# A change to a kernel

A Trainium2 kernel in raw Bass. Each change is traced through the code before it is run; then its result is given, and at the end why.

## The inputs

The reference program's inputs, by name, type and shape:

~~~text
x: float32 [3125, 128]
src: int32 [53125]
dst: int32 [53125]
edge_attr_128: float32 [53125, 128]
L0_gnn_W_fs: float32 [128, 64]
L0_gnn_b_fs: float32 [64]
L0_gnn_W_gn: float32 [128, 128]
L0_gnn_b_gn: float32 [128]
L0_gnn_W_gin: float32 [64, 128]
L0_gnn_b_gin: float32 [128]
L1_gnn_u: float32 [16, 128]
L1_gnn_W1: float32 [128, 512]
L1_gnn_b1: float32 [128]
L1_gnn_W2: float32 [128, 384]
L1_gnn_b2: float32 [128]
~~~

## The kernel

This version passes the check below. Parts that the changes do not touch are left out, as marked.

~~~python
import concourse.bass as bass
from concourse import mybir
from contextlib import ExitStack
N_NODES, N_EDGES, F, FE = 3125, 53125, 128, 64
P = 128
NT = -(-N_NODES // P)
NPAD = NT * P
TG = 4
GROUPS = [range(t, min(t + TG, NT)) for t in range(0, NT, TG)]
NG = len(GROUPS)
AHEAD = 2
LAG = 3
CH = 512
TPC = CH // P
RING = 4
RING2 = 8
NCH = -(-N_EDGES // (CH * RING2)) * RING2
EPAD = NCH * CH
HALF = EPAD // 2
NCH1 = NCH // 2
EC = EPAD // P
TPG = TPC - 1
NSPLIT = 3
QUARTERS = [range(NT * n // RING, NT * (n + 1) // RING) for n in range(RING)]
NHOT = NCH // RING - 1
HC = EC // NCH1
PAIR = 2
XTRA = NCH1 // RING - 1
XK = 1
XJ = TPG - 1
EPS = 1e-5
DST_PAD = NPAD
WARM_UP = (36, 24)
MID = 2048
SKIP = 1 << 17
def gnn_program(nc, x, src1, src_hot1, src2, src_hot2, dst, edge_t, w_fs, b_fs, w_gn, b_gn, w_gin, b_gin, u, w1_t, b1,
                w2_t, b2, out):
    fp32, bf16, i32, u8 = mybir.dt.float32, mybir.dt.bfloat16, mybir.dt.int32, mybir.dt.uint8
    fp16 = mybir.dt.float16
    ALU = mybir.AluOpType
    ACT = mybir.ActivationFunctionType
    with ExitStack() as ctx:
        def sb(name, shape, dt=fp32):
            return ctx.enter_context(nc.sbuf_tensor(name, shape, dt))
        def sem(name):
            return ctx.enter_context(nc.semaphore(name))
        def sems(name, n):
            return [sem(f"{name}{i}") for i in range(n)]
        p_tab = nc.dram_tensor("p_tab", (NPAD, FE), fp32).ap()
        b_tab = nc.dram_tensor("b_tab", (NPAD, F), fp32).ap()
        same_dram = nc.dram_tensor("same_dram", (1, EPAD), u8).ap()
        max_rows = nc.dram_tensor("max_rows", (HALF, 2 * FE), fp32).ap()
        seed_rows = nc.dram_tensor("seed_rows", (EPAD, F), fp32).ap()
        sum_rows = nc.dram_tensor("sum_rows", (EPAD, F), fp32).ap()
# ... lines 55 to 86 left out
        res = agg2_t[:, 1, :, :, :]
        node_wide = agg2_t[:, :, :, :, :].rearrange("p a k t e -> p (a k t e)").bitcast(fp16)[:, 0:NT * P]
        node_wide = node_wide.rearrange("p (t e) -> p t e", t=NT)
        agg2_t = agg2_t[:, 0, :, :, :]
# ... lines 91 to 105 left out
        sizes = [2 * NT * NSPLIT * FE, 2 * 2 * NT * 2 * P, 4 * NT * FE, 2 * NT * P]
        ends = [sum(sizes[:n + 1]) for n in range(len(sizes))]
        parts, hot_src, rest, hot_x = (same2[:, e - n:e].bitcast(dt)
                                       for e, n, dt in zip(ends, sizes, (bf16, bf16, fp32, bf16)))
        hot_x = hot_x.rearrange("p (t e) -> p t e", t=NT)
        parts = parts.rearrange("p (t c) -> p t c", t=NT)
        hot_src = hot_src.rearrange("p (k t h e) -> p k t h e", k=2, t=NT, h=2)
        rest = rest.rearrange("p (t f) -> p t f", t=NT)
        src_i = sb("src_i", [P, NCH1, 2], i32)
        src_m = sb("src_m", [P, 2, 2], fp16)
        row_parts = sb("row_parts", [P, 2, NSPLIT, 2, FE], bf16)
        row_parts2 = row_parts[:, 0, :, :, :].rearrange("p s h f -> p s (h f)")
        src_x = sb("src_x", [P, XTRA], i32)
        src_mx = sb("src_mx", [P, 1], fp16)
        src_wx = sb("src_wx", [P, P], fp16)
        x_low = sb("x_low", [P, FE])
        src_i2 = sb("src_i2", [P, NHOT], i32)
        src_m2 = sb("src_m2", [P, 1], fp16)
        hot_lo = sb("hot_lo", [P, 2, HC // PAIR, P, PAIR], bf16)
        hot_hi = sb("hot_hi", [P, 2, HC // PAIR, NT, PAIR], bf16)
        ones = sb("ones", [P, P])
        upto = sb("upto", [P, NT])
        before = sb("before", [P, NT])
        seg_begin = sb("seg_begin", [P, NT])
        seg_end = sb("seg_end", [P, NT])
        seg_count = sb("seg_count", [P, NT])
        empty = sb("empty", [P, NT])
# ... lines 133 to 144 left out
        rows = sb("rows", [P, RING2, TPC, F])
        edges = sb("edges", [P, RING, CH])
        dst_now, dst_before, dst_hi_i, dst_lo_i = (edges[:, k, 0:EC].bitcast(i32) for k in range(RING))
        seeds = sb("seeds", [P, RING, TPC, F])
        zeros = seeds[:, 0:2, :, :].rearrange("p k r f -> p (k r f)")
        fill = sb("fill", [P, 2, CH])
        msg = sb("msg", [P, 2, CH])
        scan = sb("scan", [P, 2, CH])
        back = sb("back", [P, RING, CH])
        ps = [ctx.enter_context(nc.psum_tensor(f"ps{i}", [P, 2 * CH], fp32)) for i in range(4)]
        bank = [ps[i // 2][:, (i % 2) * CH:(i % 2 + 1) * CH] for i in range(8)]
        hist = bank[4][:, 0:NT]
        seg_ps = bank[4][:, P:P + 2 * NT]
        row_psx = bank[7][:, 0:NSPLIT * FE]
        src_psx = bank[6][:, P:P + P // 2].bitcast(fp16)
        bias_ps = bank[5][:, 0:2 * F]
        src_ps2 = bank[6][:, 0:P // 2].bitcast(fp16)
        row_ps2 = bank[7][:, 0:NSPLIT * F]
        row_ps = bank[5][:, 0:2 * NSPLIT * FE]
        src_ps = bank[6][:, 0:P].bitcast(fp16).rearrange("p (h e) -> p h e", h=2)
        x_loaded = sems("x_loaded", NG)
        w0_loaded = sem("w0_loaded")
        w12_loaded = sem("w12_loaded")
        dst_loaded = sem("dst_loaded")
        mid_loaded = sem("mid_loaded")
# ... lines 170 to 201 left out
        node_wide_ready = sem("node_wide_ready")
        idents_ready = sem("idents_ready")
        src_loaded = sem("src_loaded")
        hi_made = sem("hi_made")
        rest_made = sem("rest_made")
        mid_made = sem("mid_made")
        parts_ready = sem("parts_ready")
        staged = sem("staged")
        spread = sem("spread")
        hot_src_ready = sem("hot_src_ready")
        row_made = sem("row_made")
        staged_x = sem("staged_x")
        copied_x = sem("copied_x")
        hotx_ready = sem("hotx_ready")
        quarterx_done = sem("quarterx_done")
        x_half = sem("x_half")
        x_summed = sem("x_summed")
        row_split = sem("row_split")
        b_hi_made = sem("b_hi_made")
        b_rest_made = sem("b_rest_made")
        b_mid_made = sem("b_mid_made")
        b_parts_ready = sem("b_parts_ready")
        staged2 = sem("staged2")
        spread2 = sem("spread2")
        hot2_ready = sem("hot2_ready")
# ... lines 227 to 275 left out
        def gathers1(k, n):
            return (2 * TPG - 1) * n + 1 if k == XK else 2 * TPG * n
        def gathers2(k):
            return (TPC - 1, int(k == 0)) if k % RING == 0 else (TPC, 0)
        @block.sync
        def _(sp):
            x_v = x.rearrange("(t p) f -> p t f", p=P)
            def load_row(to, row, done):
                sp.dma_start(to, row.unsqueeze(0).to_broadcast([P, to.shape[-1]])).then_inc(done, 16)
            for q, g in enumerate(GROUPS):
                sp.dma_start(xs[:, g.start:g.stop, :], x_v[:, g.start:g.stop, :]).then_inc(x_loaded[q], 16)
# ... lines 287 to 300 left out
            def feed1(i, k):
                g = RING * i + k
                if not isinstance(i, int):
                    sp.wait_ge(got1[k], 16 * gathers1(k, i))
                sp.dma_start(pick[:, k, 0:2 * TPG], src1[bass.ds(g, 1), :, :].rearrange("o p c -> (o p) c")
                             ).then_inc(pick1_loaded[k], 16)
            def zero1(i, k):
                g = RING * i + k
                sp.dma_start(seed_blocks[bass.ds(g, 1), :, :].rearrange("o p c -> (o p) c"), zeros[:, :]
                             ).then_inc(zeroed, 16)
# ... lines 311 to 315 left out
            for q, g in enumerate(GROUPS):
                sp.wait_ge(p_relued, q + 1)
                sp.dma_start(p_v[:, g.start:g.stop, :], p_out[:, g.start:g.stop, :]).then_inc(p_stored, 16)
            sp.dma_start(mid_i[:, :], dst[0:1, HALF:HALF + 1].to_broadcast([P, 1])).then_inc(mid_loaded, 16)
            load_row(bias_g2[:, 0, :], b_gn, w12_loaded)
            load_row(bias_g2[:, 1, :], b_gin, w12_loaded)
# ... lines 322 to 339 left out
            for k in range(RING):
                sp.wait_ge(stored1[k], 16 * (NCH1 // RING))
            sp.dma_start(carry[:, :], max_rows[HALF - 1:HALF, 0:FE].to_broadcast([P, FE])).then_inc(carry_loaded, 16)
            b_v = b_tab.rearrange("(t p) f -> p t f", p=P)
            sp.wait_ge(row_made, NCH1)
            sp.wait_ge(quarterx_done, RING * XTRA)
            piece = EPAD // NG // P * P
            for q, g in enumerate(GROUPS):
                e0, e1 = q * piece, (q + 1) * piece if q + 1 < NG else EPAD
                sp.wait_ge(agg_got[q], 16 * len(g))
                sp.dma_start(same2[:, e0:e1], same_dram[0:1, e0:e1].to_broadcast([P, e1 - e0])).then_inc(same2_loaded, 16)
                sp.wait_ge(b_ready, q + 1)
                sp.dma_start(b_v[:, g.start:g.stop, :], ab[:, g.start:g.stop, F:2 * F]).then_inc(b_stored, 16)
            seed_chunks = seed_rows.rearrange("(c p r) f -> c p (r f)", p=P, r=TPC)
            def pick2(i, k):
                c = RING2 * i + k
                if not isinstance(i, int):
                    each, more = gathers2(k)
                    sp.wait_ge(got2[k], 16 * (each * i + more))
                elif k < RING:
                    sp.wait_ge(got1[k], 16 * gathers1(k, NCH1 // RING))
                sp.dma_start(pick[:, k, 0:TPC], src2[bass.ds(c, 1), :, :].rearrange("o p c -> (o p) c")
                             ).then_inc(pick2_loaded[k], 16)
# ... lines 363 to 452 left out
            def gather2(i, k):
                c = RING2 * i + k
                pool.wait_ge(pick2_loaded[k], 16 * i + 16)
                if not isinstance(i, int):
                    pool.wait_ge(summed, c - RING2 + 1)
                pool.sem_inc(turn, 1)
                each, more = gathers2(k)
                for j in range(each + more if isinstance(i, int) else each):
                    nc.gpsimd.indirect_dma_start(
                        out=rows[:, k, j, :], out_offset=None, in_=b_tab[:, :],
                        in_offset=bass.IndirectOffsetOnAxis(ap=pick[:, k, j:j + 1], axis=0),
                    ).then_inc(got2[k], 16)
# ... lines 465 to 478 left out
        def _(act):
            def norm_std(q, phase):
                n, g = phase * NG + q, GROUPS[q]
                act.wait_ge(var_done, n + 1)
                nc.scalar.activation(std[:, g.start:g.stop], mv[:, g.start:g.stop, 1], ACT.Sqrt,
                                     bias=eps[:, 0:1]).then_inc(std_done, 1)
            def relu_ht(q, phase):
                n, g = phase * NG + q, GROUPS[q]
                act.wait_ge(ht_made, n + 1)
                nc.scalar.activation(ht[:, g.start:g.stop, :].rearrange("p t f -> p (t f)"),
                                     bank[n % 2][:, 0:len(g) * P], ACT.Relu).then_inc(ht_ready, 1)
            act.wait_ge(dve_consts, 1)
            nc.scalar.activation(std[:, 0:1], eps[:, 0:1], ACT.Sqrt).then_inc(act_warm, 1)
# ... lines 492 to 506 left out
            def store1(i, k):
                g = RING * i + k
                act.wait_ge(back1, g + 1)
                if not (isinstance(i, int) and i == 0):
                    act.wait_ge(stored1[k], 16 * i)
                nc.scalar.copy(back[:, k, :], bank[2 + k % 2]).then_inc(copied1, 1)
                act.wait_ge(copied1, g + 1)
                act.dma_start(max_chunks[bass.ds(g, 1), :, :].rearrange("o p c -> (o p) c"), back[:, k, :]
                              ).then_inc(stored1[k], 16)
            def split_row(i, k):
                g = RING * i + k
                act.wait_ge(row_made, g + 1)
                if not (isinstance(i, int) and g < 2):
                    act.wait_ge(rows_t, g - 1)
                nc.scalar.copy(row_parts[:, k % 2, :, :, :],
                               row_ps.rearrange("p (h s f) -> p s h f", h=2, s=NSPLIT)).then_inc(row_split, 1)
# ... lines 523 to 534 left out
            def copy_agg1(q):
                m = len(GROUPS[q])
                act.wait_ge(agg1_turned, q + 1)
                if q >= 2:
                    act.wait_ge(gin_done, q - 1)
                nc.scalar.copy(agg1_t[:, q % 2, 0:m, :].rearrange("p t f -> p (t f)"), bank[2][0:FE, 0:m * P]
                               ).then_inc(agg1_t_ready, 1)
# ... lines 542 to 544 left out
            for q, g in enumerate(GROUPS):
# ... lines 546 to 549 left out
                nc.scalar.copy(ab[:, g.start:g.stop, F:2 * F],
                               bank[6][:, 0:len(g) * F].rearrange("p (t f) -> p t f", f=F)).then_inc(b_ready, 1)
                if q + AHEAD < NG:
                    norm_std(q + AHEAD, 1)
            sum_chunks = sum_rows.rearrange("(c p r) f -> c p (r f)", p=P, r=TPC)
            def relu2(i, k):
                c = RING2 * i + k
                act.wait_ge(pre_ready, c + 1)
                nc.scalar.activation(msg[:, k % 2, :], msg[:, k % 2, :], ACT.Relu).then_inc(relued, 1)
            def store2(i, k):
                c, k4 = RING2 * i + k, k % RING
                act.wait_ge(back2, c + 1)
                if not (isinstance(i, int) and c < RING):
                    act.wait_ge(stored2[k4], 32 * i + 16 * (k // RING))
                nc.scalar.copy(back[:, k4, :], bank[4 + k % 2]).then_inc(copied2, 1)
                act.wait_ge(copied2, c + 1)
                act.dma_start(sum_chunks[bass.ds(c, 1), :, :].rearrange("o p c -> (o p) c"), back[:, k4, :]
                              ).then_inc(stored2[k4], 16)
            def split_row2(i, k):
                pe_rows = 2 * i + k // RING
                act.wait_ge(quarter_done, RING * (pe_rows + 1))
                if not (isinstance(i, int) and i == 0):
                    act.wait_ge(summed, RING * pe_rows + 1)
                nc.scalar.copy(row_parts2.rearrange("p s f -> p (s f)"), row_ps2).then_inc(row2_split, 1)
            def finish2(i, k, last=False):
                if k % RING == RING - 1 and not (last and k >= RING):
                    split_row2(i, k)
                relu2(i, k)
                if not (isinstance(i, int) and i == 0 and k == 0):
                    store2(i if k else i - 1, (k - 1) % RING2)
# ... lines 580 to 583 left out
            for q, g in enumerate(GROUPS):
                act.wait_ge(b_rest_made, q + 1)
                nc.scalar.copy(b_parts[:, g.start:g.stop, F:2 * F], h[:, q % 2, 0:len(g), :]).then_inc(b_mid_made, 1)
            for k in range(RING2):
                finish2(0, k)
# ... lines 589 to 602 left out
        def _(dve):
# ... lines 604 to 606 left out
            dve.wait_ge(iota_ready, 1)
            nc.vector.tensor_scalar(node_m[:, :], node_i[:, :], MID, None, ALU.subtract).then_inc(node_m_ready, 1)
            def norm_stats(q, phase):
                n, g = phase * NG + q, GROUPS[q]
                for t in g:
                    last = nc.vector.bn_stats(stats[:, t, :], xs[:, t, :])
                last.then_inc(stats_done, 1)
                dve.wait_ge(stats_done, n + 1)
                for t in g:
                    last = nc.vector.bn_aggr(mv[:, t, :], stats[:, t, :])
                last.then_inc(var_done, 1)
            def norm_scale(q, phase):
                n, g = phase * NG + q, GROUPS[q]
                g0, g1 = g.start, g.stop
                dve.wait_ge(std_done, n + 1)
                nc.vector.reciprocal(rstd[:, g0:g1], std[:, g0:g1]).then_inc(rstd_done, 1)
                dve.wait_ge(rstd_done, n + 1)
                nc.vector.scalar_tensor_tensor(out=shift[:, g0:g1], in0=mv[:, g0:g1, 0], scalar=-1.0,
                                               in1=rstd[:, g0:g1], op0=ALU.mult, op1=ALU.mult
                                               ).then_inc(norm_ready, 1)
            def make_p(q):
                g = GROUPS[q]
                m = len(g)
                dve.wait_ge(p_made, q + 1)
                nc.vector.tensor_tensor(p_out[:, g.start:g.stop, :],
                                        bank[2 + q % LAG][:, 0:m * FE].rearrange("p (t f) -> p t f", f=FE),
                                        bias_p[:, :].unsqueeze(1).to_broadcast([P, m, FE]), ALU.add).then_inc(p_pre, 1)
                dve.wait_ge(p_pre, q + 1)
                nc.vector.tensor_scalar_max(p_out[:, g.start:g.stop, :], p_out[:, g.start:g.stop, :], 0.0
                                            ).then_inc(p_relued, 1)
# ... lines 637 to 659 left out
            nc.vector.tensor_copy(ident_h[:, :], ident[:, :]).then_inc(idents_ready, 1)
            def stage(i, k):
                g = RING * i + k
                if not (isinstance(i, int) and g < 2):
                    dve.wait_ge(spread, g - 1)
                nc.vector.tensor_scalar(src_m[:, k % 2, :], src_i[:, bass.ds(g, 1), :].rearrange("p o h -> p (o h)"),
                                        MID, None, ALU.subtract).then_inc(staged, 1)
            def hots(i, k):
                g = RING * i + k
                dve.wait_ge(spread, g + 1)
                if not (isinstance(i, int) and g < 2):
                    dve.wait_ge(row_made, g - 1)
                nc.vector.tensor_tensor(hot_src[:, k % 2, :, :, :],
                                        src_ps.unsqueeze(1).to_broadcast([P, NT, 2, P]),
                                        node_wide[:, :, :].unsqueeze(2).to_broadcast([P, NT, 2, P]), ALU.is_equal
                                        ).then_inc(hot_src_ready, 1)
            def stage_x(n):
                if not (isinstance(n, int) and n == 0):
                    dve.wait_ge(spread, RING * n - 2)
                nc.vector.tensor_scalar(src_mx[:, :], src_x[:, bass.ds(n, 1)], MID, None, ALU.subtract
                                        ).then_inc(staged_x, 1)
            def copy_x(n):
                dve.wait_ge(spread, RING * n + 2 if not (isinstance(n, int) and n == 0) else 1)
                if not (isinstance(n, int) and n == 0):
                    dve.wait_ge(hotx_ready, RING * n)
                nc.vector.tensor_copy(src_wx[:, :], src_psx).then_inc(copied_x, 1)
            def hots_x(n, k):
                g = QUARTERS[k]
                dve.wait_ge(copied_x, n + 1)
                if not (isinstance(n, int) and n == 0):
                    dve.wait_ge(quarterx_done, RING * (n - 1) + k + 1)
                nc.vector.tensor_tensor(hot_x[:, g.start:g.stop, :],
                                        src_wx[:, :].unsqueeze(1).to_broadcast([P, len(g), P]),
                                        node_wide[:, g.start:g.stop, :], ALU.is_equal).then_inc(hotx_ready, 1)
            def add_x(n):
                dve.wait_ge(quarterx_done, RING * (n + 1))
                nc.vector.tensor_copy(x_low[:, :], row_psx[:, 2 * FE:]).then_inc(x_half, 1)
                dve.wait_ge(x_half, 2 * n + 1)
                nc.vector.tensor_tensor(x_low[:, :], row_psx[:, FE:2 * FE], x_low[:, :], ALU.add).then_inc(x_half, 1)
                dve.wait_ge(x_half, 2 * n + 2)
                dve.wait_ge(rows_t, RING * n + XK + 1)
                nc.vector.tensor_tensor(rows[:, XK, XJ, FE:], row_psx[:, 0:FE], x_low[:, :], ALU.add
                                        ).then_inc(x_summed, 1)
            dve.wait_ge(src_loaded, 48)
            stage(0, 0)
            stage(0, 1)
            stage_x(0)
            dve.wait_ge(node_wide_ready, 1)
            hots(0, 0)
            copy_x(0)
            dve.wait_ge(hi_made, 1)
            nc.vector.tensor_tensor(rest[:, :, :], p_out[:, :, :], parts[:, :, 0:FE], ALU.subtract).then_inc(rest_made, 1)
            for q, g in enumerate(GROUPS):
                dve.wait_ge(g_made, q + 1)
                dve.wait_ge(h_ready, q + 1)
                nc.vector.tensor_tensor(xs[:, g.start:g.stop, :], xs[:, g.start:g.stop, :],
                                        bank[q % 2][:, 0:len(g) * F].rearrange("p (t f) -> p t f", f=F), ALU.add
                                        ).then_inc(x0_added, 1)
                if q == NG // 2:
                    dve.wait_ge(mid_made, 1)
                    nc.vector.tensor_tensor(parts[:, :, 2 * FE:], rest[:, :, :], parts[:, :, FE:2 * FE], ALU.subtract
                                            ).then_inc(parts_ready, 1)
            nc.vector.tensor_scalar(dst_hi_i[:, :], dst_now[:, :], 7, None, ALU.arith_shift_right)
            nc.vector.tensor_scalar(dst_lo_i[:, :], dst_now[:, :], P - 1, None, ALU.bitwise_and).then_inc(split_dst, 1)
            dve.wait_ge(split_dst, 1)
            nc.vector.tensor_copy(dst_hi[:, :], dst_hi_i[:, :])
            nc.vector.tensor_copy(dst_lo[:, :], dst_lo_i[:, :])
            dve.wait_ge(iota_ready, 1)
            nc.vector.tensor_copy(iota_bf[:, :, :], iota_i[:, :].unsqueeze(2).to_broadcast([P, P, PAIR]))
            nc.vector.tensor_copy(node_f[:, :], node_i[:, :])
            dve.wait_ge(mid_loaded, 16)
            nc.vector.tensor_copy(mid_f[:, :], mid_i[:, :]).then_inc(split_dst, 1)
            dve.wait_ge(split_dst, 2)
            nc.vector.tensor_scalar(is_mid[:, :], node_f[:, :], mid_f[:, 0:1], None, ALU.is_equal)
            dve.wait_ge(w12_loaded, 16 * 8)
            nc.vector.tensor_copy(u0_wide[:, :], u0[:, 0:1].to_broadcast([P, P])).then_inc(u0_ready, 1)
            nc.vector.tensor_tensor(bias_g[:, :], bias_g2[:, 0, :], bias_g2[:, 1, :], ALU.add).then_inc(bias_ready, 1)
            dve.wait_ge(bias_made, 1)
            nc.vector.tensor_tensor(bias_a[:, :], bias_ps[:, 0:F], bias_12[:, 0, :], ALU.add)
            nc.vector.tensor_tensor(bias_y[:, :], bias_ps[:, F:], bias_12[:, 1, :], ALU.add).then_inc(bias_ready, 1)
            def scan1(i, k):
                g = RING * i + k
                peeled = isinstance(i, int) and i == 0
                if not peeled or k >= 2:
                    dve.wait_ge(hist_added, g - 1)
                sets = HC // PAIR
                nc.vector.tensor_tensor(hot_hi[:, k % 2, :, :, :],
                                        dst_hi[:, bass.ds(HC * g, HC)].rearrange("p (s o c) -> p s o c", s=sets, o=1)
                                        .to_broadcast([P, sets, NT, PAIR]),
                                        iota_bf[:, 0:NT, :].unsqueeze(1).to_broadcast([P, sets, NT, PAIR]),
                                        ALU.is_equal)
                nc.vector.tensor_tensor(hot_lo[:, k % 2, :, :, :],
                                        dst_lo[:, bass.ds(HC * g, HC)].rearrange("p (s o c) -> p s o c", s=sets, o=1)
                                        .to_broadcast([P, sets, P, PAIR]),
                                        iota_bf[:, :, :].unsqueeze(1).to_broadcast([P, sets, P, PAIR]),
                                        ALU.is_equal).then_inc(hot_ready, 1)
                if not peeled or k > 0:
                    dve.wait_ge(scanned1, g)
                if not peeled or k >= 2:
                    dve.wait_ge(back1, g - 1)
                dve.wait_ge(rows_t, g + 1)
                nc.vector.tensor_tensor_scan(scan[:, k % 2, :], same1[:, bass.ds(CH * g, CH)], bank[k % 2],
                                             scan[:, (k + 1) % 2, CH - 1:CH], ALU.mult, ALU.max
                                             ).then_inc(scanned1, 1)
            dve.wait_ge(same1_loaded, 32)
            stage(0, 2)
            hots(0, 1)
            hots_x(0, 0)
            stage(0, 3)
            def work1(i, k, builds=True, ahead=True):
                scan1(i, k)
                if k == 0 and not (isinstance(i, int) and i == 0):
                    add_x(i - 1)
                if ahead or k + 2 < RING:
                    hots(i + (k + 2) // RING, (k + 2) % RING)
                if k == RING - 1 and builds and ahead:
                    copy_x(i + 1)
                if (builds and ahead) or (ahead and k + 1 < RING):
                    hots_x(i + (k + 1) // RING, (k + 1) % RING)
                if k == 1 and builds and ahead:
                    stage_x(i + 1)
                if ahead:
                    stage(i + 1, k)
            for k in range(RING):
                work1(0, k)
            with dve.Fori(1, NCH1 // RING - 2) as i:
                for k in range(RING):
                    work1(i, k)
            for k in range(RING):
                work1(NCH1 // RING - 2, k, builds=False)
            for k in range(RING):
                work1(NCH1 // RING - 1, k, builds=False, ahead=False)
            step = [0]
            def link(ins):
                step[0] += 1
                ins.then_inc(seg_step, 1)
                dve.wait_ge(seg_step, step[0])
            dve.wait_ge(hist_done, 1)
            link(nc.vector.tensor_copy(seg_count[:, :], hist))
            dve.wait_ge(seg_moved, 1)
            link(nc.vector.tensor_tensor_scan(upto[:, :], zeros_bf[:, 0:NT], seg_ps[:, NT:], 0.0, ALU.add, ALU.add))
            link(nc.vector.tensor_tensor(before[:, :], upto[:, :], seg_ps[:, NT:], ALU.subtract))
            link(nc.vector.tensor_tensor(seg_begin[:, :], before[:, :], seg_ps[:, 0:NT], ALU.add))
            link(nc.vector.tensor_tensor(seg_end[:, :], seg_begin[:, :], seg_count[:, :], ALU.add))
            nc.vector.tensor_scalar(empty[:, :], seg_count[:, :], 0.0, None, ALU.is_equal)
            nc.vector.tensor_scalar(filled[:, :], seg_count[:, :], 0.0, None, ALU.is_gt)
            link(nc.vector.tensor_scalar(last_f[:, :], seg_end[:, :], -1.0, 0.0, ALU.add, ALU.max))
            link(nc.vector.tensor_scalar(upper[:, :], last_f[:, :], float(HALF), float(1 - EPAD), ALU.is_ge, ALU.mult))
            link(nc.vector.scalar_tensor_tensor(out=max_at_f[:, :], in0=last_f[:, :], scalar=2.0, in1=upper[:, :],
# ... lines 809 to 815 left out
            dve.wait_ge(carry_loaded, 16)
            link(nc.vector.tensor_tensor(carried[:, :, :], carry[:, :].unsqueeze(1).to_broadcast([P, NT, FE]),
                                         is_mid[:, :].unsqueeze(2).to_broadcast([P, NT, FE]), ALU.mult))
            dve.wait_ge(bias_ready, 2)
            dve.wait_ge(x0_added, NG)
            nc.vector.tensor_tensor(xs[:, :, :], xs[:, :, :], bias_g[:, :].unsqueeze(1).to_broadcast([P, NT, F]),
                                    ALU.add).then_inc(bias_ready, 1)
            nstep = [0]
            def nlink(ins):
                nstep[0] += 1
                ins.then_inc(node_step, 1)
                dve.wait_ge(node_step, nstep[0])
            def clean_agg1(q):
                g0, g1 = GROUPS[q].start, GROUPS[q].stop
                dve.wait_ge(agg_got[q], 16 * (g1 - g0))
                nlink(nc.vector.tensor_tensor(agg1[:, g0:g1, :], agg1[:, g0:g1, :],
                                              filled[:, g0:g1].unsqueeze(2).to_broadcast([P, g1 - g0, FE]), ALU.mult))
                nc.vector.tensor_tensor(agg1[:, g0:g1, :], agg1[:, g0:g1, :], carried[:, g0:g1, :], ALU.max
                                        ).then_inc(agg1_ready, 1)
            def add_gin(q):
                g0, g1 = GROUPS[q].start, GROUPS[q].stop
                dve.wait_ge(gin_done, q + 1)
                nc.vector.tensor_tensor(xs[:, g0:g1, :], xs[:, g0:g1, :],
                                        bank[3][:, 0:(g1 - g0) * F].rearrange("p (t f) -> p t f", f=F), ALU.add
                                        ).then_inc(x1_ready, 1)
                dve.wait_ge(x1_ready, q + 1)
            def norm(q):
                n = NG + q
                norm_scale(q, 1)
                dve.wait_ge(norm_ready, n + 1)
                dve.wait_ge(ht_made, n - 1)
                for j, t in enumerate(GROUPS[q]):
                    last = nc.vector.tensor_scalar(h[:, n % 2, j, :], xs[:, t, :], rstd[:, t:t + 1], shift[:, t:t + 1],
                                                   ALU.mult, ALU.add)
                last.then_inc(h_ready, 1)
# ... lines 851 to 870 left out
            def fill2(i, k):
                c = RING2 * i + k
                peeled = isinstance(i, int) and i == 0
                dve.wait_ge(seeds_t, c + 1)
                if not peeled or k > 0:
                    dve.wait_ge(filled2, c)
                nc.vector.tensor_tensor_scan(fill[:, k % 2, :], same2[:, bass.ds(CH * c, CH)], bank[k % 2],
                                             fill[:, (k + 1) % 2, CH - 1:CH], ALU.mult, ALU.add
                                             ).then_inc(filled2, 1)
            def join2(i, k):
                c = RING2 * i + k
                peeled = isinstance(i, int) and i == 0
                dve.wait_ge(summed, c + 1)
                dve.wait_ge(filled2, c + 1)
                if not peeled or k >= 2:
                    dve.wait_ge(scanned2, c - 1)
                nc.vector.tensor_tensor(msg[:, k % 2, :], fill[:, k % 2, :], bank[2 + k % 2], ALU.add
                                        ).then_inc(pre_ready, 1)
            def scan2(i, k):
                c = RING2 * i + k
                peeled = isinstance(i, int) and i == 0
                dve.wait_ge(relued, c + 1)
                if not peeled or k > 0:
                    dve.wait_ge(scanned2, c)
                if not peeled or k >= 2:
                    dve.wait_ge(back2, c - 1)
                nc.vector.tensor_tensor_scan(scan[:, k % 2, :], same2[:, bass.ds(CH * c, CH)], msg[:, k % 2, :],
                                             scan[:, (k + 1) % 2, CH - 1:CH], ALU.mult, ALU.add
                                             ).then_inc(scanned2, 1)
            def stage2(n):
                if not (isinstance(n, int) and n == 0):
                    dve.wait_ge(spread2, n)
                nc.vector.tensor_scalar(src_m2[:, :], src_i2[:, bass.ds(n, 1)], MID, None, ALU.subtract
                                        ).then_inc(staged2, 1)
            def hots2(i, k):
                c, g = RING2 * i + k, QUARTERS[k % RING]
                dve.wait_ge(spread2, 2 * i + k // RING + 1)
                if not (isinstance(i, int) and c < RING):
                    dve.wait_ge(quarter_done, c - RING + 1)
                nc.vector.tensor_tensor(hot_src2[:, g.start:g.stop, :],
                                        src_ps2.unsqueeze(1).to_broadcast([P, len(g), P]),
                                        node_wide[:, g.start:g.stop, :], ALU.is_equal).then_inc(hot2_ready, 1)
            def work2(i, k, last=False):
                fill2(i, k)
                if not (isinstance(i, int) and i == 0 and k == 0):
                    scan2(i if k else i - 1, (k - 1) % RING2)
                join2(i, k)
                if not (last and k + 2 >= RING):
                    hots2(i + (k + 2) // RING2, (k + 2) % RING2)
                if k % RING == 0 and not last:
                    stage2(2 * i + k // RING + 1)
            stage2(0)
            for q in range(NG + 1):
# ... lines 924 to 932 left out
                if q > 0:
                    g0, g1 = GROUPS[q - 1].start, GROUPS[q - 1].stop
                    dve.wait_ge(b_mid_made, q)
                    dve.wait_ge(b_rest_made, min(q + 1, NG))
                    nc.vector.tensor_tensor(b_parts[:, g0:g1, 2 * F:3 * F], h[:, (q - 1) % 2, 0:g1 - g0, :],
                                            b_parts[:, g0:g1, F:2 * F], ALU.subtract).then_inc(b_parts_ready, 1)
# ... lines 939 to 949 left out
            def clean_agg2(q):
                g0, g1 = GROUPS[q].start, GROUPS[q].stop
                dve.wait_ge(agg_got[q], 32 * (g1 - g0))
                nc.vector.tensor_tensor(agg2[:, g0:g1, 0:F], agg2[:, g0:g1, 0:F],
                                        filled[:, g0:g1].unsqueeze(2).to_broadcast([P, g1 - g0, F]), ALU.mult
                                        ).then_inc(agg2_ready, 1)
            clean_agg2(0)
            for q in range(NG):
# ... lines 958 to 962 left out
                nc.vector.tensor_tensor(res[:, q % 2, 0:m, :],
                                        bank[q][:, 0:m * F].rearrange("p (t f) -> p t f", f=F),
                                        bias_y[:, :].unsqueeze(1).to_broadcast([P, m, F]), ALU.add).then_inc(out_pre, 1)
                dve.wait_ge(out_pre, q + 1)
                nc.vector.scalar_tensor_tensor(out=xs[:, g0:g1, :].rearrange("p t f -> p (t f)"),
                                               in0=res[:, q % 2, 0:m, :].rearrange("p t f -> p (t f)"), scalar=0.0,
                                               in1=xs[:, g0:g1, :].rearrange("p t f -> p (t f)"),
                                               op0=ALU.max, op1=ALU.add).then_inc(out_ready, 1)
        @block.tensor
        def _(pe):
            def turn_h(q, phase):
                n = phase * NG + q
                pe.wait_ge(h_ready, n + 1)
                if n >= 2:
                    pe.wait_ge(ht_ready, n - 1)
                for j in range(len(GROUPS[q])):
                    last = nc.tensor.transpose(bank[n % 2][:, j * P:(j + 1) * P], h[:, n % 2, j, :], ident[:, :])
                last.then_inc(ht_made, 1)
            def times(to, q, weights, made, stop=True):
                w = weights.shape[-1]
                for j, t in enumerate(GROUPS[q]):
                    last = nc.tensor.matmul(to[:, j * w:(j + 1) * w], ht[:, t, :], weights, start=True, stop=stop)
                last.then_inc(made, 1)
            def warm_up(n):
                for _ in range(n):
                    nc.tensor.matmul(bank[7][:, 0:P], zeros_bf[:, :], zeros_bf[:, :], start=True, stop=True)
# ... lines 989 to 993 left out
            for q in range(NG):
                if q + 1 < NG:
                    turn_h(q + 1, 0)
                pe.wait_ge(ht_ready, q + 1)
                if q >= LAG:
                    pe.wait_ge(p_pre, q - LAG + 1)
                times(bank[2 + q % LAG], q, w0[:, 0:FE], p_made)
            def spread_src(i, k, x=None):
                g = RING * i + k
                pe.wait_ge(staged, g + 1)
                if not (isinstance(i, int) and g == 0):
                    pe.wait_ge(hot_src_ready, g)
                if k == 2 and not (isinstance(i, int) and i == XTRA):
                    pe.wait_ge(copied_x, i + 1)
                for half in range(2):
                    last = nc.tensor.transpose(src_ps[:, half, :],
                                               src_m[:, k % 2, half:half + 1].to_broadcast([P, P]), ident_h[:, :])
                if x is not None:
                    pe.wait_ge(staged_x, x + 1)
                    last = nc.tensor.transpose(src_psx, src_mx[:, 0:1].to_broadcast([P, P]), ident_h[:, :])
                last.then_inc(spread, 1)
            def quarter_x(n, k):
                pe.wait_ge(hotx_ready, RING * n + k + 1)
                if k == 0 and not (isinstance(n, int) and n == 0):
                    pe.wait_ge(x_summed, n)
                for t in QUARTERS[k]:
                    last = nc.tensor.matmul(row_psx, hot_x[:, t, :], parts[:, t, :], start=(t == 0), stop=(t == NT - 1))
                last.then_inc(quarterx_done, 1)
            pe.wait_ge(idents_ready, 1)
            spread_src(0, 0, x=0)
            for q in range(NG):
                if q >= 2:
# ... lines 1026 to 1031 left out
            def make_rows(i, k):
                g = RING * i + k
                pe.wait_ge(hot_src_ready, g + 1)
                if not (isinstance(i, int) and g < 1):
                    pe.wait_ge(row_split, g)
                for half in range(2):
                    for t in range(NT):
                        last = nc.tensor.matmul(row_ps[:, half * NSPLIT * FE:(half + 1) * NSPLIT * FE],
                                                hot_src[:, k % 2, t, half, :], parts[:, t, :],
                                                start=(t == 0), stop=(t == NT - 1))
                last.then_inc(row_made, 1)
            def turn1(i, k, builds=True, ahead=True):
                g = RING * i + k
                peeled = isinstance(i, int) and i == 0
                pe.wait_ge(got1[k], 16 * gathers1(k, i + 1))
                if k == XK and not peeled:
                    pe.wait_ge(x_summed, i)
                if not peeled or k >= 2:
                    pe.wait_ge(scanned1, g - 1)
                for j in range(TPG):
                    nc.tensor.transpose(bank[k % 2][:, j * P:(j + 1) * P], rows[:, k, j, :], ident[:, :])
                pe.wait_ge(row_split, g + 1)
                for s in range(NSPLIT):
                    last = nc.tensor.matmul(bank[k % 2][:, TPG * P:], row_parts[:, k % 2, s, :, :].rearrange("p h f -> p (h f)"),
                                            ident_bf[:, :], start=(s == 0), stop=(s == NSPLIT - 1))
                last.then_inc(rows_t, 1)
                pe.wait_ge(hot_ready, g + 1)
                for j in range(HC):
                    last = nc.tensor.matmul(hist, hot_lo[:, k % 2, j // PAIR, :, j % PAIR],
                                            hot_hi[:, k % 2, j // PAIR, :, j % PAIR], start=False, stop=False)
                last.then_inc(hist_added, 1)
                if ahead or k + 1 < RING:
                    make_rows(i + (k + 1) // RING, (k + 1) % RING)
                if ahead:
                    quarter_x(i, k)
                if ahead or k + 3 < RING:
                    spread_src(i + (k + 3) // RING, (k + 3) % RING,
                               x=i + 1 if k == 2 and builds and ahead else None)
                pe.wait_ge(scanned1, g + 1)
                if not peeled or k >= 2:
                    pe.wait_ge(copied1, g - 1)
                for j in range(TPC):
                    last = nc.tensor.transpose(bank[2 + k % 2][:, j * P:(j + 1) * P], scan[:, k % 2, j::TPC],
                                               ident[:, :])
                last.then_inc(back1, 1)
            pe.wait_ge(x0_added, NG)
            pe.wait_ge(parts_ready, 1)
            pe.wait_ge(bias_ready, 2)
            pe.wait_ge(copied_x, 1)
            spread_src(0, 1)
            make_rows(0, 0)
            spread_src(0, 2)
            for k in range(RING):
                turn1(0, k)
            with pe.Fori(1, NCH1 // RING - 2) as i:
                for k in range(RING):
                    turn1(i, k)
            for k in range(RING):
                turn1(NCH1 // RING - 2, k, builds=False)
            for k in range(RING):
                turn1(NCH1 // RING - 1, k, builds=False, ahead=False)
            nc.tensor.matmul(hist, zeros_bf[:, :], zeros_bf[:, 0:NT], start=False, stop=True).then_inc(hist_done, 1)
            pe.wait_ge(seg_step, 1)
            nc.tensor.matmul(seg_ps[:, 0:NT], below[:, :], seg_count[:, :], start=True, stop=True)
            nc.tensor.matmul(seg_ps[:, NT:], ones[:, :], seg_count[:, :], start=True, stop=True).then_inc(seg_moved, 1)
            pe.wait_ge(copied1, NCH1)
            pe.wait_ge(bias_ready, 2)
            def turn_agg1(q):
                pe.wait_ge(agg1_ready, q + 1)
                if q > 0:
                    pe.wait_ge(agg1_t_ready, q)
                for j, t in enumerate(GROUPS[q]):
                    last = nc.tensor.transpose(bank[2][0:FE, j * P:(j + 1) * P], agg1[:, t, :], ident[:, :])
                last.then_inc(agg1_turned, 1)
            def gin(q):
                pe.wait_ge(agg1_t_ready, q + 1)
                if q > 0:
                    pe.wait_ge(x1_ready, q)
                for j in range(len(GROUPS[q])):
                    last = nc.tensor.matmul(bank[3][:, j * F:(j + 1) * F], agg1_t[:, q % 2, j, :], wgin[:, :],
                                            start=True, stop=True)
                last.then_inc(gin_done, 1)
# ... lines 1114 to 1156 left out
            def back_2(i, k):
                c = RING2 * i + k
                peeled = isinstance(i, int) and i == 0
                pe.wait_ge(scanned2, c + 1)
                if not peeled or k >= 2:
                    pe.wait_ge(copied2, c - 1)
                for j in range(TPC):
                    last = nc.tensor.transpose(bank[4 + k % 2][:, j * P:(j + 1) * P], scan[:, k % 2, j::TPC],
                                               ident[:, :])
                last.then_inc(back2, 1)
            def spread2_src(n):
                pe.wait_ge(staged2, n + 1)
                if not (isinstance(n, int) and n == 0):
                    pe.wait_ge(hot2_ready, RING * n)
                nc.tensor.transpose(src_ps2, src_m2[:, 0:1].to_broadcast([P, P]), ident_h[:, :]).then_inc(spread2, 1)
            def quarter2(i, k):
                c = RING2 * i + k
                pe.wait_ge(hot2_ready, c + 1)
                if k % RING == 0 and not (isinstance(i, int) and c == 0):
                    pe.wait_ge(row2_split, 2 * i + k // RING)
                for t in QUARTERS[k % RING]:
                    last = nc.tensor.matmul(row_ps2, hot_src2[:, t, :], b_parts[:, t, 0:NSPLIT * F],
                                            start=(t == 0), stop=(t == NT - 1))
                last.then_inc(quarter_done, 1)
            def work2(i, k, last=False):
                front2(i, k)
                if k % RING == 2 and not last:
                    spread2_src(2 * i + k // RING + 1)
                if not (last and k >= RING):
                    quarter2(i, k)
                if not (isinstance(i, int) and i == 0 and k == 0):
                    back_2(i if k else i - 1, (k - 1) % RING2)
# ... lines 1189 to 1204 left out
            def turn_agg2(q):
                pe.wait_ge(agg2_ready, q + 1)
                if q > 0:
                    pe.wait_ge(agg2_t_ready, q)
                for j, t in enumerate(GROUPS[q]):
                    last = nc.tensor.transpose(bank[7][:, j * P:(j + 1) * P], agg2[:, t, 0:F], ident[:, :])
                last.then_inc(agg2_turned, 1)
# ... lines 1212 to 1218 left out
def kernel(x, src, dst, edge_attr_128, L0_gnn_W_fs, L0_gnn_b_fs, L0_gnn_W_gn, L0_gnn_b_gn, L0_gnn_W_gin,
# ... lines 1220 to 1240 left out
    ins = [nc.dram_tensor(name, a.shape, mybir.dt.from_np(a.dtype), kind="ExternalInput").ap()
           for name, a in arrays.items()]
    out = nc.dram_tensor("out", (N_NODES, F), mybir.dt.float32, kind="ExternalOutput").ap()
# ... lines 1244 to 1247 left out
~~~

## The check

Each version is built for the chip and then run in the instruction-level simulator with its race detector on. The run must end, and the outputs must be finite and agree with the reference within bounds. A version can fail by a data race, a semaphore race, a deadlock, NaN or inf, wrong values, a read of memory that it has not written, or a refusal by the build. The simulator fills memory that was never written with NaN and refuses most reads of bytes that still belong to an earlier tile.

## Change 1, to the kernel above

~~~diff
--- before.py
+++ after.py
@@ -117,7 +117,6 @@
         row_parts2 = row_parts[:, 0, :, :, :].rearrange("p s h f -> p s (h f)")
         src_x = sb("src_x", [P, XTRA], i32)
         src_mx = sb("src_mx", [P, 1], fp16)
-        src_wx = sb("src_wx", [P, P], fp16)
         x_low = sb("x_low", [P, FE])
         src_i2 = sb("src_i2", [P, NHOT], i32)
         src_m2 = sb("src_m2", [P, 1], fp16)
@@ -154,7 +153,7 @@
         ps = [ctx.enter_context(nc.psum_tensor(f"ps{i}", [P, 2 * CH], fp32)) for i in range(4)]
         bank = [ps[i // 2][:, (i % 2) * CH:(i % 2 + 1) * CH] for i in range(8)]
         hist = bank[4][:, 0:NT]
-        seg_ps = bank[4][:, P:P + 2 * NT]
+        seg_ps = bank[4][:, 2 * P:2 * P + 2 * NT]
         row_psx = bank[7][:, 0:NSPLIT * FE]
         src_psx = bank[6][:, P:P + P // 2].bitcast(fp16)
         bias_ps = bank[5][:, 0:2 * F]
@@ -211,7 +210,6 @@
         hot_src_ready = sem("hot_src_ready")
         row_made = sem("row_made")
         staged_x = sem("staged_x")
-        copied_x = sem("copied_x")
         hotx_ready = sem("hotx_ready")
         quarterx_done = sem("quarterx_done")
         x_half = sem("x_half")
@@ -675,21 +673,16 @@
                                         ).then_inc(hot_src_ready, 1)
             def stage_x(n):
                 if not (isinstance(n, int) and n == 0):
-                    dve.wait_ge(spread, RING * n - 2)
+                    dve.wait_ge(spread, RING * n - 2 if not (isinstance(n, int) and n == 1) else 1)
                 nc.vector.tensor_scalar(src_mx[:, :], src_x[:, bass.ds(n, 1)], MID, None, ALU.subtract
                                         ).then_inc(staged_x, 1)
-            def copy_x(n):
-                dve.wait_ge(spread, RING * n + 2 if not (isinstance(n, int) and n == 0) else 1)
-                if not (isinstance(n, int) and n == 0):
-                    dve.wait_ge(hotx_ready, RING * n)
-                nc.vector.tensor_copy(src_wx[:, :], src_psx).then_inc(copied_x, 1)
             def hots_x(n, k):
                 g = QUARTERS[k]
-                dve.wait_ge(copied_x, n + 1)
+                dve.wait_ge(spread, RING * n + 2 if not (isinstance(n, int) and n == 0) else 1)
                 if not (isinstance(n, int) and n == 0):
                     dve.wait_ge(quarterx_done, RING * (n - 1) + k + 1)
                 nc.vector.tensor_tensor(hot_x[:, g.start:g.stop, :],
-                                        src_wx[:, :].unsqueeze(1).to_broadcast([P, len(g), P]),
+                                        src_psx.unsqueeze(1).to_broadcast([P, len(g), P]),
                                         node_wide[:, g.start:g.stop, :], ALU.is_equal).then_inc(hotx_ready, 1)
             def add_x(n):
                 dve.wait_ge(quarterx_done, RING * (n + 1))
@@ -706,7 +699,6 @@
             stage_x(0)
             dve.wait_ge(node_wide_ready, 1)
             hots(0, 0)
-            copy_x(0)
             dve.wait_ge(hi_made, 1)
             nc.vector.tensor_tensor(rest[:, :, :], p_out[:, :, :], parts[:, :, 0:FE], ALU.subtract).then_inc(rest_made, 1)
             for q, g in enumerate(GROUPS):
@@ -762,24 +754,21 @@
                                              scan[:, (k + 1) % 2, CH - 1:CH], ALU.mult, ALU.max
                                              ).then_inc(scanned1, 1)
             dve.wait_ge(same1_loaded, 32)
+            hots_x(0, 0)
+            hots(0, 1)
             stage(0, 2)
-            hots(0, 1)
-            hots_x(0, 0)
-            stage(0, 3)
             def work1(i, k, builds=True, ahead=True):
                 scan1(i, k)
                 if k == 0 and not (isinstance(i, int) and i == 0):
                     add_x(i - 1)
                 if ahead or k + 2 < RING:
                     hots(i + (k + 2) // RING, (k + 2) % RING)
-                if k == RING - 1 and builds and ahead:
-                    copy_x(i + 1)
                 if (builds and ahead) or (ahead and k + 1 < RING):
                     hots_x(i + (k + 1) // RING, (k + 1) % RING)
                 if k == 1 and builds and ahead:
                     stage_x(i + 1)
-                if ahead:
-                    stage(i + 1, k)
+                if ahead or k + 3 < RING:
+                    stage(i + (k + 3) // RING, (k + 3) % RING)
             for k in range(RING):
                 work1(0, k)
             with dve.Fori(1, NCH1 // RING - 2) as i:
@@ -1003,8 +992,10 @@
                 pe.wait_ge(staged, g + 1)
                 if not (isinstance(i, int) and g == 0):
                     pe.wait_ge(hot_src_ready, g)
-                if k == 2 and not (isinstance(i, int) and i == XTRA):
-                    pe.wait_ge(copied_x, i + 1)
+                if not isinstance(i, int):
+                    pe.wait_ge(hotx_ready, g - 1)
+                elif g > 0:
+                    pe.wait_ge(hotx_ready, min(max(g - 1, 1), RING * XTRA))
                 for half in range(2):
                     last = nc.tensor.transpose(src_ps[:, half, :],
                                                src_m[:, k % 2, half:half + 1].to_broadcast([P, P]), ident_h[:, :])
@@ -1055,6 +1046,9 @@
                     last = nc.tensor.matmul(bank[k % 2][:, TPG * P:], row_parts[:, k % 2, s, :, :].rearrange("p h f -> p (h f)"),
                                             ident_bf[:, :], start=(s == 0), stop=(s == NSPLIT - 1))
                 last.then_inc(rows_t, 1)
+                if ahead or k + 2 < RING:
+                    spread_src(i + (k + 2) // RING, (k + 2) % RING,
+                               x=i + 1 if k == RING - 1 and builds and ahead else None)
                 pe.wait_ge(hot_ready, g + 1)
                 for j in range(HC):
                     last = nc.tensor.matmul(hist, hot_lo[:, k % 2, j // PAIR, :, j % PAIR],
@@ -1064,9 +1058,6 @@
                     make_rows(i + (k + 1) // RING, (k + 1) % RING)
                 if ahead:
                     quarter_x(i, k)
-                if ahead or k + 3 < RING:
-                    spread_src(i + (k + 3) // RING, (k + 3) % RING,
-                               x=i + 1 if k == 2 and builds and ahead else None)
                 pe.wait_ge(scanned1, g + 1)
                 if not peeled or k >= 2:
                     pe.wait_ge(copied1, g - 1)
@@ -1077,10 +1068,8 @@
             pe.wait_ge(x0_added, NG)
             pe.wait_ge(parts_ready, 1)
             pe.wait_ge(bias_ready, 2)
-            pe.wait_ge(copied_x, 1)
             spread_src(0, 1)
             make_rows(0, 0)
-            spread_src(0, 2)
             for k in range(RING):
                 turn1(0, k)
             with pe.Fori(1, NCH1 // RING - 2) as i:
~~~

### Trace

Step 1. Hunks in order.
- SBUF `src_wx` (256 B a partition) is removed.
- `seg_ps` moves in bank 4 from columns 128:178 to 256:306.
- Semaphore `copied_x` is removed.
- `stage_x` waits `spread` 1 when n is 1; `copy_x` goes; `hots_x` waits on `spread` and reads `src_psx` in bank 6 directly.
- The early `copy_x(0)` call goes.
- DVE prologue becomes `hots_x(0,0)`, `hots(0,1)`, `stage(0,2)`; in `work1`, `stage` runs three chunks ahead instead of four.
- `spread_src` replaces its `copied_x` wait by `hotx_ready` waits.
- In `turn1`, `spread_src` runs two chunks ahead, right after `rows_t`; the x transpose is attached at k=3.
- The PE prologue drops the `copied_x` wait and `spread_src(0,2)`.

Step 2. Constants. NT=25, NCH=104, NCH1=52, NCH1//RING=13, XTRA=12, so there are 48 `hots_x` calls. Flat g is 4i+k. The dynamic loops run i=1..10, with 0, 11 and 12 peeled.

Step 3. `seg_ps`: is the new range legal and free? 256+50=306 is below 512, and `hist` keeps 0:25. The two `start=True` matmuls clear bits in the same bank as before, and `hist` has been copied out before `seg_step` reaches 1. DVE reads exactly the 50 columns written, under the same name.

Step 4. Operand legality of the new read. `src_psx` is bank 6 words 128:192, which is 128 fp16. The other input, `node_wide`, is in SBUF and the output `hot_x` is SBUF bf16. One PSUM tensor input is allowed by the Trainium skill's PSUM page, and narrow dtypes may be read there. `hots` already has the same form.

Step 5. Does x data survive in PSUM across four chunks of `src_ps` transposes? Those write words 0:128 of the bank; x is at 128:192. The PSUM page states that a first write or a transpose clears bits over the bank, not data. Each 2-byte transpose writes 128 elements, an even contiguous run from an aligned word, so it touches no neighbour. Nothing accumulates in bank 6 here.

Step 6. Bank conflict: can PE write bank 6 during a `hots_x` read? DVE in work1(g') runs `hots(g'+2)`, which waits `spread` g'+3, then `hots_x` of flat m=g'+1. So that read starts after spread m+1 has completed. PE's spread m+2 waits `hotx_ready >= m+1`, which counts flats 0..m.
- First: flat 0 needs spread 1 and runs before `hots(0,1)`; spread_src(0,1) waits max(0,1)=1. Spread g=2 waits 1, and flat 1 follows `hots(0,2)`, which waits `spread` 3. Spread g=3 waits 2.
- Middle: flat 20 runs in work1(19) after `hots(21)` waits `spread` 22; spread g=22 waits `hotx_ready` 21.
- Last: flat 47 runs in work1(46), after `spread` 49. Spread g=49 waits min(48,48)=48, while 50 and 51 are capped at 48, the total ever reached.
Each read therefore has a closed window.

Step 7. Does each group read the right x? x=n goes with spread g=4n+1, issued in turn1(n-1,3), which makes `spread` 4n+2. `hots_x(n,0)` waits RING*n+2, a match. The overwrite follows flat 4n-1, since that spread waits `hotx_ready` 4n. For n=0, x rides on spread 0 and the wait is 1. The last x is 11, issued by turn1(10,3) inside the loop; i=11 has `builds=False`.

Step 8. `src_mx` reuse. `stage_x(n)` overwrites what x=n-1 read; that transpose completes at `spread` 4(n-1)+2=4n-2, which is the wait. For n=1 the reader was spread 0, count 1, so the special case is right. In the loop n=i+1 is at least 2. The n-th value is staged in work1(n-1,1), before turn1(n-1,3) needs `staged_x` n+1.

Step 9. `src_m` reuse and counts. `stage(g)` waits `spread` g-1, covering spread g-2 on the same slot. Calls: the prologue stages 0,1,2; work1(0,0) stages 3; later calls stage g'+3, ending with stage(12,3) at i=12, k=0. The total is 52, each once. Spreads: prologue 0,1; turn1(g) makes g+2; at i=12, k=0,1 make 50 and 51. Also 52.

Step 10. Deadlock in the prologue? DVE needs only `spread` 1 for `hots_x(0,0)`; PE made it at `spread_src(0,0,x=0)`. PE passes `x0_added`, `parts_ready` and `bias_ready`, all signalled earlier on DVE, then waits `hotx_ready` 1. A new dependence is that spread_src(0,1) now follows `same1_loaded`. The producer of that load is in left-out lines; nothing printed makes it depend on spread 1 or on row 0.

Step 11. Deadlock in the steady state? In turn1(g), spread g+2 needs `staged` g+3, `hot_src_ready` g+2 and `hotx_ready` g+1, all from work1(g-1). Those in turn need `spread` g+2 (turn1(g-1)), `row_made` g (turn1(g-2)) and `quarterx_done` g-3 (turn1(g-4)). DVE's scan1(g) needs `rows_t` g+1, signalled ahead of the moved spread, and its `hot_ready` comes before its waits. Concrete g=3: staged 6, hot sources 5, hotx 4 and staged_x 2 all come from work1(0,1) and work1(0,2). In work1(4), `add_x(0)` needs `quarterx_done` 4 from turn1(3), whose flat 3 came from work1(2). `quarter_x(1,0)` needs `x_summed` 1, which follows `rows_t` only. No cycle.

Step 12. Waits removed with `copy_x`: `hotx_ready >= RING*n` guarded `src_wx`, which is gone; its bank role is taken over in step 6. Overwriting `hot_x` remains guarded by `quarterx_done`. DVE now reads `src_psx` late, after the bias work. Between spread 0 and that read, printed PE outputs are banks 0/1 by their DVE readers and 5 for bias. Part of that PE stretch is left out.

Step 13. Bank 6 after the phase: the last new read, flat 47, precedes `hots(12,1)` through `hots(12,3)` on DVE, so whatever orders later bank-6 writes after those reads also covers it. The semaphores in the changed waits, `spread` and `hotx_ready`, are each raised only by compute instructions of one engine and rise monotonically, so none of these waits has two meanings.

Step 14. No fault was found. The riskiest new access is DVE's `src_psx` read in bank 6 beside PE's `src_ps` transposes; `pe.wait_ge(hotx_ready, g - 1)` together with `spread >= g + 1` in the preceding `hots` closes it. Some risk stays in the unseen prologue lines. The forecast is a pass.

Verdict before the run: it passes the check (chance of passing: 90 in 100).

### Result

The version passed the check.

## Why change 1 passed

A near version failed with a data race:

~~~text
PsumBankConflict: PSUM bank conflict (core 0): PE WRITE(ps3) and the earlier DVE READ(ps3) both use PSUM bank 6, partitions 0-31, and nothing orders them: the earlier instruction is DVE instruction #111 and engine PE is only synchronized with DVE instructions through #110.
Prior Instruction I-1872 : DVE TensorTensor wait:S[spread]>=1 out=[dt.bfloat16@same2_set+20800:[[26624, 128], [1, 768]]] in=[dt.float16@ps3_set+256:[[2048, 128], [0, 6], [1, 128]], dt.float16@agg2_t_set:[[4096, 128], [1, 768]]] op=AluOpType.is_equal  update:S[hotx_ready]++1
[cut]
~~~

From that version to this one:

~~~diff
--- before.py
+++ after.py
@@ -995,6 +995,6 @@
                 if not isinstance(i, int):
                     pe.wait_ge(hotx_ready, g - 1)
-                elif g > 1:
-                    pe.wait_ge(hotx_ready, min(g - 1, RING * XTRA))
+                elif g > 0:
+                    pe.wait_ge(hotx_ready, min(max(g - 1, 1), RING * XTRA))
                 for half in range(2):
                     last = nc.tensor.transpose(src_ps[:, half, :],
~~~

The easiest place to break is the first trip. The old code copied `src_psx` to SBUF and PE waited `pe.wait_ge(copied_x, 1)` before `spread_src(0, 1)`. Now DVE reads bank 6 directly in `hots_x(0, 0)`, while `spread_src(0, 1)` transposes into `src_ps` in the same bank. Its older wait, `hot_src_ready` at 1, covers only `hots(0, 0)`, which DVE issues earlier.

The line that orders them is `elif g > 0:` with `min(max(g - 1, 1), RING * XTRA)`, which makes g=1 wait for `hotx_ready` 1. The near version had `elif g > 1:`, so g=1 had no such wait. Its message names the DVE read with `spread]>=1`, a 768-element output (6 tiles of 128) and an update of `hotx_ready`, which is `hots_x(0, 0)`. The PE writer is not named; likely it is `spread_src(0, 1)`.

Later trips hold: spread g waits for `hotx_ready` g-1, covering flats 0 to g-2. Flat g-1 starts only after `hots` of g has waited for `spread` g+1. The cap 48 equals the 12 times 4 increments.

The rule is from the PSUM page and the message: two engines on one bank and quadrant must be ordered, even at different columns. Columns 0:128 and 128:192 do not separate these accesses.

The trace in hindsight. The forecast was right. Step 6 decided it, with spread_src(0,1) waiting `max(0,1)=1`. Step 11 has two false phrases. "its `hot_ready` comes before its waits": for all but the first two chunks, `dve.wait_ge(hist_added, g - 1)` comes first, satisfied by turn1(g-2). "which follows `rows_t` only": `x_summed` 1 also follows `quarterx_done` 4 and `x_half` 2. Neither makes a cycle. Steps 10 and 12 rested on left-out lines, the producer of `same1_loaded` and part of the PE prologue, and step 13 on unprinted orderings of later bank-6 writes. The simulator's pass settles those doubts for the checker; a chip run is not run.

To carry over. When an SBUF copy of PSUM data is replaced by direct reads, check that every later write by another engine to that bank waits for the readers, including the first peeled trip, even where the columns are disjoint.
